# A change to a kernel

A Trainium2 kernel in raw Bass. Each change is traced through the code before it is run; then its result is given, and at the end why.

## The inputs

The reference program's inputs, by name, type and shape:

~~~text
x: float32 [6250, 256]
src: int32 [100000]
dst: int32 [100000]
edge_weight: float32 [100000]
L0_gnn_eps: float32 [1]
L0_gnn_W1: float32 [256, 256]
L0_gnn_b1: float32 [256]
L0_gnn_g1: float32 [256]
L0_gnn_be1: float32 [256]
L0_gnn_W2: float32 [256, 256]
L0_gnn_b2: float32 [256]
L0_gnn_g2: float32 [256]
L0_gnn_be2: float32 [256]
L0_ffn_Wr: float32 [256, 8]
L0_ffn_br: float32 [8]
L0_ffn_ln_g: float32 [8, 256]
L0_ffn_ln_b: float32 [8, 256]
L0_ffn_W1: float32 [8, 256, 1024]
L0_ffn_b1: float32 [8, 1024]
L0_ffn_W2: float32 [8, 1024, 256]
L0_ffn_b2: float32 [8, 256]
L1_gnn_c1_w1: float32 [256, 256]
L1_gnn_c1_b1: float32 [256]
L1_gnn_c1_w2: float32 [256, 256]
L1_gnn_c1_b2: float32 [256]
L1_gnn_c1_g: float32 [256]
L1_gnn_c1_b: float32 [256]
L1_gnn_bn1_g: float32 [256]
L1_gnn_bn1_b: float32 [256]
L1_gnn_c2_w1: float32 [256, 256]
L1_gnn_c2_b1: float32 [256]
L1_gnn_c2_w2: float32 [256, 256]
L1_gnn_c2_b2: float32 [256]
L1_gnn_c2_g: float32 [256]
L1_gnn_c2_b: float32 [256]
L1_gnn_bn2_g: float32 [256]
L1_gnn_bn2_b: float32 [256]
L1_ffn_sW1: float32 [256, 256]
L1_ffn_sb1: float32 [256]
L1_ffn_sW2: float32 [256, 128]
L1_ffn_sb2: float32 [128]
L1_ffn_sW3: float32 [128, 256]
L1_ffn_sb3: float32 [256]
L1_ffn_eW1: float32 [4, 256, 128]
L1_ffn_eb1: float32 [4, 128]
L1_ffn_eW2: float32 [4, 128, 64]
L1_ffn_eb2: float32 [4, 64]
L1_ffn_eW3: float32 [4, 64, 256]
L1_ffn_eb3: float32 [4, 256]
L1_ffn_gW: float32 [256, 4]
L1_ffn_gb: float32 [4]
~~~

## The kernel

This version passes the check below. Parts that the changes do not touch are left out, as marked.

~~~python
from contextlib import ExitStack
import numpy as np
import concourse.bass as bass
from concourse import mybir
F32 = mybir.dt.float32
I32 = mybir.dt.int32
I16 = mybir.dt.int16
BF16 = mybir.dt.bfloat16
ALU = mybir.AluOpType
ACT = mybir.ActivationFunctionType
AX = mybir.AxisListType
P = 128
N = 6250
D = 256
KD = D // P
NB = 50
FULL = N // P
REST = N - FULL * P
BLK = 2 * P
NJ = NB // 2
LAST = N - (NJ - 1) * BLK
EDGES = 100000
SRC, DST, WEIGHT = range(3)
EPT = 784
G = 4
# ... lines 26 to 28 left out
RING = 7
# ... lines 30 to 32 left out
COPIES = 3
# ... lines 34 to 45 left out
COLS = SPARE // P
# ... lines 47 to 50 left out
def take(eng, sem, n=1):
    eng.wait_ge(sem, n)
    eng.sem_inc(sem, -n)
def chain(eng, ins, sem):
    ins.then_inc(sem, 1)
    take(eng, sem)
# ... lines 57 to 61 left out
        def sb(what, shape, dt=F32):
            return ctx.enter_context(nc.sbuf_tensor(f"{tag}_{what}", shape, dt))
        def sem(what):
            used.append(nc.alloc_semaphore(f"{tag}_{what}"))
            return used[-1]
# ... lines 67 to 72 left out
def carve(area, start, shape):
    size = int(np.prod(shape))
    v = area[:, start:start + size]
    if len(shape) == 2:
        v = v.rearrange("p (a b) -> p a b", b=shape[1])
    if len(shape) == 3:
        v = v.rearrange("p (a b c) -> p a b c", b=shape[1], c=shape[2])
    return v
# ... lines 81 to 85 left out
        af = flat(c.A)
# ... lines 87 to 91 left out
        at = 3 * size + ZERO
# ... lines 93 to 100 left out
        pads, consts, spare_made, floats, made, v = (sem(n) for n in ("pads", "consts", "spare_made", "floats", "made", "v"))
        list_turned, list_copied, edges_asked = sem("list_turned"), sem("list_copied"), sem("edges_asked")
# ... lines 103 to 229 left out
def scattered_sum(nc, c, a):
# ... lines 231 to 233 left out
    def run(block, sb, sem):
        tf = flat(c.T)
        msg = carve(tf, 0, (LR * G, D))
        at = MSG + LR * GE // 2
# ... lines 238 to 249 left out
        v, small = sem("v"), sem("small")
# ... lines 251 to 408 left out
        def _(dve):
# ... lines 410 to 423 left out
            def pick(g, s, key):
                take(dve, pick_free[s])
                for j in range(G):
                    ins = ts(picks[s][:, j, :], c.iota[:], key(j), c.edges[:, WEIGHT, bass.ds(g * G + j, 1)], ALU.is_equal, ALU.mult)
# ... lines 428 to 489 left out
def finish_stats(dve, act_go, act_done, c, v, at=slice(0, NB)):
    begin_stats(dve, act_go, c, v, at)
    finish_roots(dve, act_done, c, v, at)
def norm_block(act, c, out, j):
    for q in range(2):
        t = j * 2 + q
        ins = act.activation(out[:, q, :], tile_at(c.X, t), ACT.Identity,
# ... lines 497 to 504 left out
def segment_sum(nc, c, edges, take_from, add_to, ranges, next_slot, next_w):
    def run(block, sb, sem):
# ... lines 507 to 533 left out
        def _(act):
# ... lines 535 to 538 left out
            def scale(q, h):
                act.wait_ge(landed[h], q * (16 * G) + 16 * G)
                for j in range(G):
                    m = msg[:, h * G + j, :]
                    ins = act.activation(m, m, ACT.Identity, scale=edge[:, h, WEIGHT, j:j + 1])
# ... lines 544 to 573 left out
        def _(dve):
            def matrices(h, skip, s):
                cols = c.iota[:][:, None, :].to_broadcast([P, G, P])
                keys = edge[:, h, add_to, :][:, :, None].to_broadcast([P, G, P])
                if skip is None:
                    ins = dve.tensor_tensor(hot[:, s], cols, keys, ALU.is_equal)
                else:
                    ins = dve.scalar_tensor_tensor(hot[:, s], cols, c.first[:, bass.ds(skip, 1)], keys, ALU.add, ALU.is_equal)
# ... lines 582 to 595 left out
            with dve.Fori(0, NG // RING) as q:
                last = None
                for h in range(RING):
# ... lines 599 to 602 left out
                    last = (h, *node_tiles(mybir.EngineType.DVE, q * RING + h))
                finish(*last)
    stage(nc, run, "segment_sum")
def blocks(eng, body):
# ... lines 607 to 630 left out
def pair(sem, name):
    return [sem(f"{name}{s}") for s in range(2)]
def cols_block(c, j):
    return c.T[:, :, bass.ds(j * BLK, BLK)]
def pcols(c, name, n=KD, skip=0):
    at = c.pat[name][0] + skip
    return c.pcol[:, at:at + n]
def turn_to_cols(pe, c, row, turn):
    for s in range(2):
        for k in range(KD):
            mm = pe.transpose(turn[:, k * BLK + s * P:k * BLK + (s + 1) * P], row[:, s, k * P:(k + 1) * P], c.ident[:])
    return mm
def store_cols(act, c, j, src, bias):
    for m in range(KD):
        ins = act.activation(c.T[:, m, bass.ds(j * BLK, BLK)], src[:, m * BLK:(m + 1) * BLK], ACT.Identity,
                             bias=bias[:, m:m + 1])
    return ins
def apply_affine(act, c, out, src, func):
    for m in range(KD):
        ins = act.activation(out[:, m, :], src[:, m, :], func, bias=c.affine[:, 1, m:m + 1], scale=c.affine[:, 0, m:m + 1])
# ... lines 651 to 657 left out
def stats_blocks(dve, c, stats, stored):
    def one(j, n):
        take(dve, stored)
        for m in range(KD):
            ins = dve.bn_stats(stats[:, m, bass.ds(j, 1), :].rearrange("p a s -> p (a s)"), c.T[:, m, bass.ds(j * BLK, n)])
# ... lines 663 to 676 left out
def summed_product(nc, c, w, w_ready, bias, gamma, beta):
    CH = 2
    NC = -(-NJ // CH)
    RC = 4 if COPIES == 3 else 3
    def run(block, sb, sem):
        row = [sb(f"row{s}", [P, 2, D]) for s in range(2)]
        stats, agg = sb("stats", [P, KD, NJ, 6]), sb("agg", [P, KD, 2])
        grown = sb("grown", [P, NB])
        part = [carve(flat(c.A), r * COPIES * CH * BLK * KD, (COPIES, CH * BLK * KD)) for r in range(RC)]
        turn, out = c.ps[0:2], c.ps[2:4]
# ... lines 687 to 706 left out
        def _(act):
            def copy(j):
                s = j % 2
                take(act, turned[s])
                act.sem_inc(row_free[s], 1)
                if j % CH == CH - 1:
                    act.sem_inc(part_free[j // CH % RC], 1)
                act.copy(cols_block(c, j), turn[s][:].rearrange("p (k n) -> p k n", k=KD)).then_inc(in_t, 1)
# ... lines 715 to 727 left out
        def _(pe):
            def turn_sum(j):
                s, last = j % 2, part_of(j)[:, COPIES - 1, :]
# ... lines 731 to 809 left out
def norm_product(nc, c, w, w_ready, bias, gamma, beta):
    def run(block, sb, sem):
# ... lines 812 to 814 left out
        normed, prod, out_free = sem("normed"), pair(sem, "prod"), pair(sem, "out_free")
# ... lines 816 to 830 left out
        def _(dve):
            stat = stats_blocks(dve, c, stats, stored)
            def store(j, s, n=BLK):
                take(dve, prod[s])
                for m in range(KD):
                    ins = dve.tensor_scalar(c.T[:, m, bass.ds(j * BLK, BLK)], out[s][:, m * BLK:(m + 1) * BLK],
# ... lines 837 to 867 left out
def norm_to_rows(nc, c, residual):
    def run(block, sb, sem):
        col = [sb(f"col{s}", [P, KD, BLK]) for s in range(2)]
        sum_ = [sb(f"sum{s}", [P, 2, D]) for s in range(2)]
        turn = c.ps[0:2]
# ... lines 873 to 916 left out
def message_rows(nc, c, w, w_ready, b_dram, from_x):
    def run(block, sb, sem):
        bias = sb("bias", [P, D])
        col = [sb(f"col{s}", [P, KD, BLK]) for s in range(2)]
        row = [sb(f"row{s}", [P, 2, D]) for s in range(2)]
        rows = c.A
        turn, out = c.ps[0:2], c.ps[2:4]
        w_in, v, go, done, kept, stored = (sem(n) for n in ("w_in", "v", "go", "done", "kept", "stored"))
        h_out, stats_ready, row_free = sem("h_out"), sem("stats_ready"), pair(sem, "row_free")
        row_ready, turned, col_ready, col_free = (pair(sem, n) for n in ("row_ready", "turned", "col_ready", "col_free"))
        prod, out_free, added = pair(sem, "prod"), pair(sem, "out_free"), sem("added")
        @block.sync
        def _(sp):
            sp.dma_start(bias[:], b_dram[None, :].to_broadcast([P, D])).then_inc(w_in, 16)
# ... lines 931 to 937 left out
        def _(act):
            if from_x:
                root(act, go, done, c.rstd)
                take(act, stats_ready)
                def norm(j, s):
                    take(act, row_free[s])
                    norm_block(act, c, row[s], j).then_inc(row_ready[s], 1)
            else:
                def norm(j, s):
                    take(act, col_free[s])
                    apply_affine(act, c, col[s], cols_block(c, j), ACT.Relu).then_inc(col_ready[s], 1)
# ... lines 949 to 954 left out
        def _(pe):
            def turn_rows(s):
                take(pe, row_ready[s])
                turn_to_cols(pe, c, row[s], turn[s]).then_inc(turned[s], 1)
# ... lines 959 to 972 left out
        def _(dve):
            def copy(s):
                take(dve, turned[s])
                take(dve, col_free[s])
                dve.sem_inc(row_free[s], 1)
                dve.tensor_copy(col[s][:], turn[s][:].rearrange("p (k n) -> p k n", k=KD)).then_inc(col_ready[s], 1)
# ... lines 979 to 1003 left out
def router(nc, c, a, wr_name, br_name, ne, moe):
    HB, HR = 5, 3
    XC = 10
    def run(block, sb, sem):
        wr, br = sb("wr", [P, KD, ne]), sb("br", [P, ne])
        row = [sb(f"row{s}", [P, 2, D]) for s in range(2)]
# ... lines 1010 to 1012 left out
        logit, prob, eid, cand, pick1, pick2 = (carve(work, i * n3, (NB, ne)) for i in range(6))
        small = [carve(work, 6 * n3 + i * NB, (NB,)) for i in range(12)]
        top, total, p1, p2, first, q1, q2 = small[:7]
        tot, cum, cum2, pos = (carve(work, 3600 + i * n3, (NB, ne)) for i in range(4))
        turn, lg = c.ps[0:2], c.ps[2:4]
        w_in, v, go, done, mlp_in = (sem(n) for n in ("w_in", "v", "go", "done", "mlp_in"))
        row_ready, turned, col_ready, col_free, lg_ready = (pair(sem, n) for n in ("row_ready", "turned", "col_ready", "col_free", "lg_ready"))
        iota_done, exp_go, exp_done, kept = (sem(n) for n in ("iota_done", "exp_go", "exp_done", "kept"))
        rank_go, rank_done = sem("rank_go"), sem("rank_done")
        in_t, stats_ready, row_free = sem("in_t"), sem("stats_ready"), pair(sem, "row_free")
# ... lines 1023 to 1028 left out
        slots = sb("slots", [P, COLS]) if moe else None
# ... lines 1030 to 1034 left out
        scale2_ready, x_ready, x_out = sem("scale2_ready"), sem("x_ready"), sem("x_out")
        end, endi = sb("end", [P, E8]), sb("endi", [P, E8], I32)
        base, end_last = sb("base", [P, E8]), sb("end_last", [P, 1])
# ... lines 1038 to 1040 left out
        def _(sp):
            sp.dma_start(wr[:], a[wr_name].rearrange("(k p) n -> p k n", p=P)).then_inc(w_in, 16)
            sp.dma_start(br[:], a[br_name][None, :].to_broadcast([P, ne])).then_inc(w_in, 16)
            sp.wait_ge(w_in, 32)
            if moe:
                tokens = c.xn_dram.rearrange("(p t) d -> p (t d)", t=NB)
                for q in range(NB // XC):
                    sp.wait_ge(x_ready, q + 1)
# ... lines 1049 to 1055 left out
            else:
                loads, _ = mlp_weights(c, a)
                for view, source in loads:
                    sp.dma_start(view, source).then_inc(mlp_in, 16)
                sp.wait_ge(mlp_in, 16 * len(loads))
# ... lines 1061 to 1075 left out
        def _(act):
# ... lines 1077 to 1080 left out
            def norm(j, s):
                take(act, row_free[s])
                norm_block(act, c, row[s], j).then_inc(row_ready[s], 1)
# ... lines 1084 to 1092 left out
            act.activation(prob, logit, ACT.Exp).then_inc(exp_done, 1)
            if moe:
                act.wait_ge(scale2_ready, 1)
                for t in range(NB):
                    ins = act.activation(c.A[:, t, :], c.X[:, t, :], ACT.Identity,
                                         bias=shift2[:, t:t + 1], scale=scale2[:, t:t + 1])
                    if t % XC == XC - 1:
                        ins.then_inc(x_ready, 1)
# ... lines 1101 to 1105 left out
        def _(pe):
            def turn_rows(s):
                take(pe, row_ready[s])
                turn_to_cols(pe, c, row[s], turn[s]).then_inc(turned[s], 1)
            def logits(j, s):
# ... lines 1111 to 1115 left out
                mm.then_inc(lg_ready[s], 1)
            pe.wait_ge(w_in, 32)
            ahead(pe, turn_rows, logits)
            if moe:
                take(pe, rank_go)
                pe.matmul(c.ps[4][:, 0:n3], c.upper[:], cand.rearrange("p t e -> p (t e)"), start=True, stop=True)
                pe.matmul(c.ps[5][:, 0:n3], c.ones[:], cand.rearrange("p t e -> p (t e)"), start=True, stop=True).then_inc(rank_done, 1)
# ... lines 1123 to 1131 left out
        def _(dve):
# ... lines 1133 to 1143 left out
            def copy(s):
                take(dve, turned[s])
                dve.sem_inc(row_free[s], 1)
                if not moe:
                    take(dve, col_free[s])
                chain(dve, dve.tensor_copy(col[s][:], turn[s][:].rearrange("p (k n) -> p k n", k=KD)), v)
                dve.sem_inc(col_ready[s], 1)
                if not moe:
                    dve.sem_inc(in_t, 1)
            def read(j, s):
                take(dve, lg_ready[s])
                for q in range(2):
                    tt(logit[:, bass.ds(j * 2 + q, 1), :].rearrange("p t e -> p (t e)"),
                       lg[s][:, q * ne:(q + 1) * ne], br[:], ALU.add).then_inc(v, 1)
# ... lines 1158 to 1168 left out
            tt(logit, logit, bcast(top, ne), ALU.subtract).then_inc(exp_go, 1)
# ... lines 1170 to 1204 left out
            tt(cand, pick1, pick2, ALU.add).then_inc(rank_go, 1)
# ... lines 1206 to 1209 left out
            step = 1
# ... lines 1211 to 1246 left out
            for q in range(n2 // HB):
# ... lines 1248 to 1251 left out
                for u in range(HB):
                    n = q * HB + u
                    ins = ts(hot_tile[r][:, u, :], tiles[:], both(column)[:, n:n + 1], both(value)[:, n:n + 1], ALU.is_equal, ALU.mult)
                ins.then_inc(hot_ready[r], 1)
# ... lines 1256 to 1263 left out
            ts(over[:], full[:], float(SPARE + TOKEN_ROWS), -float(TOKEN_ROWS), ALU.is_ge, ALU.mult).then_inc(v, 1)
# ... lines 1265 to 1269 left out
def expert_ffn(nc, c, a):
    SLOTS = SLOTS_FFN
    LOADS = 4 * 16
    last_step = lambda eng: eng.value_load(c.last_step[0:1, 0:1], min_val=STEPS_MIN - 1, max_val=MT // SLOTS - 1)
    def run(block, sb, sem):
        tf, af = flat(c.T), flat(c.A)
# ... lines 1276 to 1286 left out
        turn, ph, py = c.ps[0], c.ps[1:3], c.ps[3:5]
        slots = lambda name: [sem(f"{name}{s}") for s in range(SLOTS)]
# ... lines 1289 to 1294 left out
        def _(sp):
            def load(i, s):
# ... lines 1297 to 1301 left out
                sp.dma_start(b2[s], one(a["L0_ffn_b2"]).to_broadcast([P, D])).then_inc(slot_in[s], 16)
# ... lines 1303 to 1311 left out
        def _(pool):
# ... lines 1313 to 1324 left out
            last = last_step(pool)
# ... lines 1326 to 1333 left out
            for s in range(SLOTS):
                pool.wait_ge(y_out[s], last * 32 + 32)
# ... lines 1336 to 1346 left out
        def _(pe):
            def turn_x(q, s):
                pe.wait_ge(rows_in[s], q * 32 + 32)
                turn_to_cols(pe, c, xs[s], turn).then_inc(turned, 1)
# ... lines 1351 to 1371 left out
            last = last_step(pe)
# ... lines 1373 to 1378 left out
        def _(dve):
# ... lines 1380 to 1408 left out
            last = last_step(dve)
# ... lines 1410 to 1418 left out
def combine_message(nc, c, w, w_ready, b_dram):
    PARTS = ((0, 6), (6, 16), (16, 26), (26, 38), (38, 50))
    WIDE = 12
    def run(block, sb, sem):
        bias, one = sb("bias", [P, D]), sb("one", [P, P], BF16)
        pieces, left, third, part = sb("pieces", [P, 2, D], BF16), sb("left", [P, D]), sb("third", [P, D], BF16), sb("part", [P, D])
# ... lines 1425 to 1427 left out
        row = [sb(f"row{s}", [P, 2, D]) for s in range(2)]
        turn, out = c.ps[0:2], c.ps[2:4]
        b_in, v, go, done, stored, h_out = (sem(n) for n in ("b_in", "v", "go", "done", "stored", "h_out"))
        y_in, y_free, stats_ready = pair(sem, "y_in"), pair(sem, "y_free"), [sem(f"stats_ready{n}") for n in range(len(PARTS))]
        row_ready, turned, col_ready, row_free, col_free = (pair(sem, n) for n in ("row_ready", "turned", "col_ready", "row_free", "col_free"))
        prod, out_free, one_made = pair(sem, "prod"), pair(sem, "out_free"), sem("one_made")
        made = sem("made")
        @block.sync
        def _(sp):
# ... lines 1437 to 1443 left out
            sp.dma_start(bias[:], b_dram[None, :].to_broadcast([P, D])).then_inc(b_in, 16)
# ... lines 1445 to 1453 left out
        def _(pool):
            tt, ts = pool.tensor_tensor, pool.tensor_scalar
            for n in range(3):
                ts(mask[:, n:n + 1], c.node[:, 0:1], float(n * 32), None, ALU.is_equal).then_inc(made, 1)
            pool.memset(one[:], 1.0).then_inc(made, 1)
# ... lines 1459 to 1461 left out
            tt(left[:], bias[:], third[:], ALU.subtract).then_inc(made, 1)
            ts(part[:], third[:], mask[:, 0:1], None, ALU.mult).then_inc(made, 1)
            take(pool, made, 2)
            chain(pool, pool.tensor_copy(third[:], left[:]), made)
            tt(left[:], left[:], third[:], ALU.subtract).then_inc(made, 1)
            ts(bias[:], third[:], mask[:, 1:2], None, ALU.mult).then_inc(made, 1)
            take(pool, made, 2)
            tt(part[:], part[:], bias[:], ALU.add).then_inc(made, 1)
            ts(left[:], left[:], mask[:, 2:3], None, ALU.mult).then_inc(made, 1)
            take(pool, made, 2)
            chain(pool, tt(part[:], part[:], left[:], ALU.add), made)
            for q in range(2):
                pool.tensor_copy(pieces[:, q, :], part[:]).then_inc(one_made, 1)
        @block.scalar
        def _(act):
            def normed(j):
# ... lines 1478 to 1484 left out
                norm_block(act, c, row[s], j).then_inc(row_ready[s], 1)
            def turn_copy(j):
# ... lines 1487 to 1491 left out
                act.copy(col[s][:], turn[s][:].rearrange("p (k n) -> p k n", k=KD)).then_inc(col_ready[s], 1)
# ... lines 1493 to 1508 left out
        def _(pe):
            def turn_rows(j):
                s = j % 2
                take(pe, row_ready[s])
                turn_to_cols(pe, c, row[s], turn[s]).then_inc(turned[s], 1)
# ... lines 1514 to 1532 left out
        def _(dve):
# ... lines 1534 to 1537 left out
            for n, (lo, hi) in enumerate(PARTS):
                r = n % 2
                take(dve, y_in[r], 32)
                for k in range(2):
                    for t in range(lo, hi):
                        ins = dve.scalar_tensor_tensor(c.X[:, t, :], y[r][:, k, (t - lo) * D:(t - lo + 1) * D], c.pick[:, t, k:k + 1],
                                                       c.X[:, t, :], ALU.mult, ALU.add)
                    chain(dve, ins, v)
# ... lines 1546 to 1552 left out
                begin_stats(dve, go, c, v, slice(lo, hi))
                if n == 0 or n == len(PARTS) - 1:
                    close(n)
    stage(nc, run, "combine_message")
SH2, EN, EH1, EH2 = 128, 4, 128, 64
EP = EN // 2
def mlp_weights(c, a):
    af = flat(c.A)
# ... lines 1561 to 1612 stand in the diff
        def _(sp):
            sp.dma_start(wr[:], a["L1_ffn_gW"].rearrange("(k p) n -> p k n", p=P)).then_inc(w_in, 16)
# ... lines 1615 to 1620 stand in the diff
                             c.X[:, j * 2:j * 2 + 2, :]).then_inc(written, 16)
            sp.wait_ge(stored, NJ)
            sp.dma_start(out_dram[FULL * P:N, :], c.X[0:REST, FULL, :]).then_inc(written, 16)
            sp.wait_ge(written, 16 * NJ)
            sp.wait_ge(w_in, 32)
            sp.wait_ge(mlp_in, 16 * len(loads))
        @block.gpsimd
# ... lines 1628 to 1643 stand in the diff
                        t = b * 2 + q
# ... lines 1645 to 1650 stand in the diff
                if b is None:
                    return
                s = b % 2
                if b >= 2:
                    take(act, sum_free[s])
                norm_block(act, c, sum_[s], b).then_inc(residual_ready[s], 1)
                if b >= 2:
                    take(act, cols_free[s])
# ... lines 1659 to 1670 stand in the diff
            def first_exp(w):
                take(act, exp_go)
                act.activation(prob[:, 0:w, :], prob[:, 0:w, :], ACT.Exp).then_inc(exp_done, 1)
            def second_exp(w):
                take(act, exp_go)
                for q in small[5:7]:
                    act.activation(q[:, 0:w], q[:, 0:w], ACT.Exp).then_inc(exp_done, 1)
            def upper():
                take(act, up_ready)
                b, e = pcols(c, "L1_ffn_sb1"), pcols(c, "L1_ffn_eb1", EN)
                for m in range(KD):
                    act.activation(h1[:, m, :], up[0][:, m * BLK:(m + 1) * BLK], ACT.Relu, bias=b[:, m:m + 1])
                for i in range(EN):
                    ins = act.activation(e1[:, i, :], up[1 + i // 2][:, i % 2 * BLK:(i % 2 + 1) * BLK], ACT.Relu, bias=e[:, i:i + 1])
                ins.then_inc(up_done, 1)
            def lower():
                take(act, low_ready)
                b, e = pcols(c, "L1_ffn_sb2", 1), pcols(c, "L1_ffn_eb2", EP)
# ... lines 1689 to 1710 stand in the diff
                    i = j - lo
                    adds, steps = tail_slot(p, i)
                    ahead_adds, _ = tail_slot(p, i + 1) if j + 1 < hi else tail_slot(p + 1, 0)
                    topping = i == hi - lo - 1 and p < last
                    w = 2 * (TAIL_PARTS[p + 1][1] - TAIL_PARTS[p + 1][0]) if p < last else 0
                    lower()
                    if topping:
                        if p + 2 <= last:
                            part_root(p + 2)
                        first_exp(w)
                    step(*steps("A"))
                    rows_ahead(adds("D"))
                    if j + 1 < NJ:
                        upper()
                    if topping:
# ... lines 1726 to 1735 stand in the diff
                if b is None:
                    return
                s = b % 2
                take(pe, cols_ready[s])
                take(pe, six_free)
                for q in range(2):
                    for k in range(KD):
                        mm = pe.transpose(six[:, q * D + k * P:q * D + (k + 1) * P], col[s][:, k, q * P:(q + 1) * P], c.ident[:])
                mm.then_inc(turned, 1)
# ... lines 1745 to 1762 stand in the diff
                for m in range(KD):
                    for k in range(KD):
                        pe.matmul(up[0][:, m * BLK:(m + 1) * BLK], sw1[:, k, m * P:(m + 1) * P], x[:, k, :],
                                  start=(k == 0), stop=(k == KD - 1))
            def upper_experts(j):
                x = cols_block(c, j)
                for i in range(EN):
                    for k in range(KD):
# ... lines 1771 to 1803 stand in the diff
                    mm.then_inc(res_ready, 1)
# ... lines 1805 to 1825 stand in the diff
                        upper_experts(j + 1)
                    step(*steps("B"))
                    third(0)
                    step(*steps("E"))
# ... lines 1830 to 1836 stand in the diff
        @block.vector
        def _(dve):
            tt = dve.tensor_tensor
            top, total, p1, p2, first, q1, q2 = small
            def rows_added(b):
                if b is None:
                    return
                s, x = b % 2, c.X[:, b * 2:b * 2 + 2, :]
                take(dve, residual_ready[s])
                take(dve, turned)
                dve.sem_inc(cols_free[s], 1)
                chain(dve, tt(sum_[s][:], sum_[s][:], six[:].rearrange("p (t d) -> p t d", t=2), ALU.add), v_dve)
                dve.sem_inc(six_free, 1)
                chain(dve, dve.scalar_tensor_tensor(x, sum_[s][:], 0.0, x, ALU.max, ALU.add), v_dve)
                dve.sem_inc(sum_free[s], 1)
                for q in range(2):
                    stat_tile(dve, c, b * 2 + q)
# ... lines 1854 to 1860 stand in the diff
                lo, hi = TAIL_PARTS[p]
                dve.drain().then_inc(v_dve, 1)
                take(dve, v_dve)
                begin_stats(dve, go, c, v_dve, slice(lo * 2, hi * 2))
            def roots(p):
                lo, hi = TAIL_PARTS[p]
                finish_roots(dve, done, c, v_dve, slice(lo * 2, hi * 2))
                dve.sem_inc(normed, 1)
            def maxima(p):
                lo, hi = TAIL_PARTS[p]
                w = 2 * (hi - lo)
                here = logit[:, lo * 2:hi * 2, :]
                chain(dve, dve.tensor_reduce(top[:, 0:w], here, AX.X, ALU.max), v_dve)
                tt(prob[:, 0:w, :], here, bcast(top[:, 0:w], ne), ALU.subtract).then_inc(exp_go, 1)
            def choices(p):
                w = 2 * (TAIL_PARTS[p][1] - TAIL_PARTS[p][0])
# ... lines 1877 to 1890 left out
                tt(q1[:, 0:w], p1[:, 0:w], p1[:, 0:w], ALU.subtract).then_inc(v_dve, 1)
                tt(q2[:, 0:w], p2[:, 0:w], p1[:, 0:w], ALU.subtract).then_inc(v_dve, 1)
                take(dve, v_dve, 2)
                dve.sem_inc(exp_go, 1)
            def gates(p):
                lo, hi = TAIL_PARTS[p]
# ... lines 1897 to 1899 left out
                chain(dve, tt(t, q1[:, 0:w], q2[:, 0:w], ALU.add), v_dve)
                chain(dve, dve.reciprocal(t, t), v_dve)
                for pick, q in ((pick1, q1), (pick2, q2)):
                    chain(dve, tt(q[:, 0:w], q[:, 0:w], t, ALU.mult), v_dve)
                    chain(dve, tt(pick[:, 0:w, :], pick[:, 0:w, :], bcast(q[:, 0:w], ne), ALU.mult), v_dve)
                chain(dve, tt(c.gate[:, lo * 2:hi * 2, 0:ne], pick1[:, 0:w, :], pick2[:, 0:w, :], ALU.add), v_dve)
                dve.sem_inc(gated, 1)
            def gate_hidden():
                take(dve, low_done)
                take(dve, wide_ready)
                e = e2.rearrange("p u n -> p (u n)")
                tt(e, e, wide[:], ALU.mult).then_inc(e2_ready, 1)
# ... lines 1912 to 1934 stand in the diff
                for j in range(lo, hi):
                    i = j - lo
                    adds, steps = tail_slot(p, i)
                    gate_hidden()
                    if i == hi - lo - 1 and p < last:
                        choices(p + 1)
                        gates(p + 1)
                        if p + 2 <= last:
                            roots(p + 2)
                    rows_added(adds("A"))
                    for at in "ABE":
                        step(*steps(at))
                    result(j)
                    step(*steps("C"))
                    rows_added(adds("D"))
                    step(*steps("D"))
                    if i == hi - lo - 2 and p < last:
                        maxima(p + 1)
                        if p + 2 <= last:
                            sums(p + 2)
    stage(nc, run, "last_rows_and_mlp")
def build(nc, a, out_dram):
    c = Chip()
    c.pat = {}
    at = 0
# ... lines 1960 to 1967 left out
    for name, at, rows in (("L0_ffn_ln_g", P, KD * E8), ("L0_ffn_ln_b", P + KD * E8, KD * E8),
                           ("L0_ffn_b1", P + 2 * KD * E8, KH * E8)):
# ... lines 1970 to 1977 left out
    with ExitStack() as ctx:
        def sb(name, shape, dt=F32):
            return ctx.enter_context(nc.sbuf_tensor(name, shape, dt))
        c.X, c.A = sb("X", [P, NB, D]), sb("A", [P, NB, D])
# ... lines 1982 to 1984 left out
        c.ident, c.upper, c.ones = (sb(n, [P, P]) for n in ("ident", "upper", "ones"))
# ... lines 1986 to 1996 left out
        c.gate, c.pick = sb("gate", [P, NB, 5]), sb("pick", [P, NB, 2])
# ... lines 1998 to 2001 left out
        c.ps = [ctx.enter_context(nc.psum_tensor(f"bank{i}", [P, 512], F32)) for i in range(8)]
# ... lines 2003 to 2032 left out
~~~

## The check

Each version is built for the chip and then run in the instruction-level simulator with its race detector on. The run must end, and the outputs must be finite and agree with the reference within bounds. A version can fail by a data race, a semaphore race, a deadlock, NaN or inf, wrong values, a read of memory that it has not written, or a refusal by the build. The simulator fills memory that was never written with NaN and refuses most reads of bytes that still belong to an earlier tile.

## Change 1, to the kernel above

~~~diff
--- before.py
+++ after.py
@@ -1561,52 +1561,57 @@
     sw1, sw2, sw3 = carve(af, 0, (KD, D)), carve(af, 512, (KD, SH2)), carve(af, 768, (D,))
     ew1 = carve(af, 1024, (EN, KD, EH1))
     ew2, ew3 = carve(af, 2048, (EN, EH2)), carve(af, 2304, (EP, D))
-    b3 = carve(af, 2816, (D,))[0:EN + 1]
     loads = [(sw1, a["L1_ffn_sW1"].rearrange("(k p) n -> p k n", p=P)),
              (sw2, a["L1_ffn_sW2"].rearrange("(k p) n -> p k n", p=P)),
              (sw3, a["L1_ffn_sW3"]),
-             (ew2, a["L1_ffn_eW2"].rearrange("e h g -> h e g")),
-             (b3[0:EN], a["L1_ffn_eb3"]), (b3[EN:EN + 1], a["L1_ffn_sb3"][None, :])]
+             (ew2, a["L1_ffn_eW2"].rearrange("e h g -> h e g"))]
     loads += [(ew3[:, u], a["L1_ffn_eW3"][2 * u:2 * u + 2].rearrange("v g o -> (v g) o")) for u in range(EP)]
     loads += [(ew1[:, e], a["L1_ffn_eW1"][e].rearrange("(k p) h -> p k h", p=P)) for e in range(EN)]
-    return loads, (sw1, sw2, sw3, ew1, ew2, ew3, b3)
-TAIL_PARTS = ((0, 4), (4, 8), (8, 12), (12, 16), (16, 20), (20, NJ))
+    return loads, (sw1, sw2, sw3, ew1, ew2, ew3)
+TAIL_PARTS = ((0, 4), (4, 9), (9, 15), (15, 23), (23, NJ))
 POINTS = ("A", "B", "E", "C", "D")
 def tail_slot(p, i):
     blocks_of = lambda n: range(*TAIL_PARTS[n]) if n < len(TAIL_PARTS) else range(0)
-    adds = dict(zip([(u, at) for u in range(3) for at in "AD"], blocks_of(p + 2)))
-    steps = dict(zip([(u, at) for u in range(3) for at in POINTS],
+    slots = range(len(blocks_of(p)) - 1)
+    adds = dict(zip([(u, at) for u in slots for at in "AD"], blocks_of(p + 2)))
+    steps = dict(zip([(u, at) for u in slots for at in POINTS],
                      [(kind, b) for b in blocks_of(p + 1) for kind in ("turn", "logits", "list")]))
     return (lambda at: adds.get((i, at))), (lambda at: steps.get((i, at), ("", 0)))
 def last_rows_and_mlp(nc, c, a, out_dram):
-    ne, W = EN, 2 * (NJ - TAIL_PARTS[-1][0])
+    ne, W = EN, 2 * max(hi - lo for lo, hi in TAIL_PARTS)
     def run(block, sb, sem):
         af = flat(c.A)
-        loads, (sw1, sw2, sw3, ew1, ew2, ew3, b3) = mlp_weights(c, a)
-        gate_col = carve(af, 3328, (BLK,))[0:EN + 1]
-        spread = carve(af, 3584, (EP, P))[0:EN + 1]
-        lists = carve(af, 3840, (BLK,))[0:ne]
+        loads, (sw1, sw2, sw3, ew1, ew2, ew3) = mlp_weights(c, a)
+        bias3 = [carve(af, 2816 + e * D, (D,)) for e in range(EN + 1)]
+        lists = [sb(f"lists{s}", [ne, BLK])[:] for s in range(2)]
         h1, e1 = carve(af, 4096, (KD, BLK)), carve(af, 4608, (EN, BLK))
         h2, e2 = carve(af, 5632, (BLK,)), carve(af, 6144, (EP, BLK))
         sum_ = [carve(af, 7424 + s * 2 * D, (2, D)) for s in range(2)]
         row = [carve(af, 8448 + s * 2 * D, (2, D)) for s in range(2)]
         col = [carve(af, 9472 + s * KD * BLK, (KD, BLK)) for s in range(2)]
+        part = [carve(af, 11200 + s * 2 * D, (2, D)) for s in range(2)]
         logit = carve(af, 10496, (NB, ne))
-        prob, cand, pick1, pick2, eid = (carve(af, 10700 + i * W * ne, (W, ne)) for i in range(5))
-        small = [carve(af, 11000 + i * W, (W,)) for i in range(7)]
+        prob, cand, pick1, pick2, eid = (carve(af, 6656 + i * W * ne, (W, ne)) for i in range(5))
+        small = [carve(af, 7000 + i * W, (W,)) for i in range(7)]
         wr, br = sb("wr", [P, KD, ne]), sb("br", [P, ne])
         up, low, wide, six, seven = c.ps[0:3], c.ps[3:5], c.ps[5], c.ps[6], c.ps[7]
-        lg, turned_list = seven[0:ne, 0:BLK], seven[:, BLK:BLK + 2 * ne]
+        head = TAIL_PARTS[0][1]
+        turn_at = lambda b: up[2] if b < head and b % 2 else seven
+        lg_at = lambda b: (up[0] if b < head else seven)[0:ne, 0:BLK]
+        list_at = lambda b: (up[1] if b < head else seven)[:, BLK:BLK + 2 * ne]
         w_in, mlp_in, v, v_dve, made = (sem(n) for n in ("w_in", "mlp_in", "v", "v_dve", "made"))
         residual_ready, sum_free, cols_ready, cols_free = (pair(sem, n) for n in ("residual_ready", "sum_free", "cols_ready", "cols_free"))
         turned, six_free, res_ready = sem("turned"), sem("six_free"), sem("res_ready")
         go, done, normed = sem("go"), sem("done"), sem("normed")
         row_ready, row_free = pair(sem, "row_ready"), pair(sem, "row_free")
-        back, x_ready, lg_ready, list_ready, list_turned, list_read = (
-            sem(n) for n in ("back", "x_ready", "lg_ready", "list_ready", "list_turned", "list_read"))
+        back, x_ready = pair(sem, "back"), pair(sem, "x_ready")
+        lg_ready, list_ready, list_turned, list_read = (sem(n) for n in ("lg_ready", "list_ready", "list_turned", "list_read"))
+        bias_in, biased, pv = sem("bias_in"), sem("biased"), sem("pv")
         exp_go, exp_done, gated = sem("exp_go"), sem("exp_done"), sem("gated")
         up_ready, up_done, low_ready, low_done = (sem(n) for n in ("up_ready", "up_done", "low_ready", "low_done"))
-        gate_turned, gate_copied, wide_ready, e2_ready = (sem(n) for n in ("gate_turned", "gate_copied", "wide_ready", "e2_ready"))
+        gate_rows = carve(af, 12224, (2, EP * P))
+        gate_spread = sem("gate_spread")
+        wide_ready, e2_ready = sem("wide_ready"), sem("e2_ready")
         stored, written = sem("stored"), sem("written")
         last = len(TAIL_PARTS) - 1
         @block.sync
@@ -1615,6 +1620,9 @@
             sp.dma_start(br[:], a["L1_ffn_gb"][None, :].to_broadcast([P, ne])).then_inc(w_in, 16)
             for view, source in loads:
                 sp.dma_start(view, source).then_inc(mlp_in, 16)
+            for e in range(EN):
+                sp.dma_start(bias3[e], a["L1_ffn_eb3"][e:e + 1, :].to_broadcast([P, D])).then_inc(bias_in, 16)
+            sp.dma_start(bias3[EN], a["L1_ffn_sb3"][None, :].to_broadcast([P, D])).then_inc(bias_in, 16)
             for j in range(NJ - 1):
                 sp.wait_ge(stored, j + 1)
                 sp.dma_start(out_dram[j * BLK:(j + 1) * BLK, :].rearrange("(t p) d -> p t d", p=P),
@@ -1628,16 +1636,9 @@
         def _(pool):
             pool.iota(eid, pattern=[[0, W], [1, ne]], base=0, channel_multiplier=0,
                       allow_small_or_imprecise_dtypes=True).then_inc(made, 1)
-            pool.memset(spread, 1.0).then_inc(v, 1)
-            pool.wait_ge(v, 1)
-            pool.affine_select(out=spread, in_=spread, compare_op=ALU.is_ge, fill=0.0,
-                               base=0, pattern=[[P, EP], [1, P]], channel_multiplier=-EH2).then_inc(v, 1)
-            pool.wait_ge(v, 2)
-            pool.affine_select(out=spread, in_=spread, compare_op=ALU.is_ge, fill=0.0,
-                               base=EH2 - 1, pattern=[[-P, EP], [-1, P]], channel_multiplier=EH2).then_inc(made, 1)
-            for p, (lo, hi) in enumerate(TAIL_PARTS):
+            def normalise(p):
                 pool.wait_ge(normed, p + 1)
-                for b in range(lo, hi):
+                for b in range(*TAIL_PARTS[p]):
                     if b >= 2:
                         take(pool, row_free[b % 2])
                     for q in range(2):
@@ -1645,6 +1646,30 @@
                         ins = pool.tensor_scalar(row[b % 2][:, q, :], c.X[:, t, :], c.rstd[:, t:t + 1], c.shift[:, t:t + 1],
                                                  ALU.mult, ALU.add)
                     ins.then_inc(row_ready[b % 2], 1)
+            def add_bias(p):
+                pool.wait_ge(gated, p + 1)
+                for b in range(*TAIL_PARTS[p]):
+                    for e in range(ne):
+                        for q in range(2):
+                            t = b * 2 + q
+                            pool.tensor_scalar(part[e % 2][:, q, :], bias3[e], c.gate[:, t, e:e + 1], None, ALU.mult).then_inc(pv, 1)
+                        take(pool, pv, 2 if e == 0 else 3)
+                        x = c.X[:, b * 2:b * 2 + 2, :]
+                        ins = pool.tensor_tensor(x, x, part[e % 2], ALU.add)
+                        if e < ne - 1:
+                            ins.then_inc(pv, 1)
+                    ins.then_inc(biased, 1)
+            normalise(0)
+            pool.wait_ge(bias_in, 16 * (EN + 1))
+            for e in range(EN):
+                pool.tensor_tensor(bias3[e], bias3[e], bias3[EN], ALU.add).then_inc(pv, 1)
+            take(pool, pv, EN)
+            normalise(1)
+            add_bias(0)
+            for p in range(1, len(TAIL_PARTS)):
+                if p + 1 <= last:
+                    normalise(p + 1)
+                add_bias(p)
         @block.scalar
         def _(act):
             def rows_ahead(b):
@@ -1659,12 +1684,12 @@
                 apply_affine(act, c, col[s], cols_block(c, b), ACT.Identity).then_inc(cols_ready[s], 1)
             def step(kind, b):
                 if kind == "turn":
-                    take(act, back)
+                    take(act, back[b % 2])
                     act.sem_inc(row_free[b % 2], 1)
-                    act.copy(cols_block(c, b), seven[:].rearrange("p (k n) -> p k n", k=KD)).then_inc(x_ready, 1)
+                    act.copy(cols_block(c, b), turn_at(b)[:].rearrange("p (k n) -> p k n", k=KD)).then_inc(x_ready[b % 2], 1)
                 if kind == "logits":
                     take(act, lg_ready)
-                    act.copy(lists, lg).then_inc(list_ready, 1)
+                    act.copy(lists[b % 2], lg_at(b)).then_inc(list_ready, 1)
             def part_root(p):
                 lo, hi = TAIL_PARTS[p]
                 root(act, go, done, c.rstd[:, lo * 2:hi * 2])
@@ -1689,22 +1714,29 @@
                 for u in range(EP):
                     act.activation(e2[:, u, :], low[1][:, u * BLK:(u + 1) * BLK], ACT.Relu, bias=e[:, u:u + 1])
                 act.activation(h2, low[0][:, 0:BLK], ACT.Relu, bias=b).then_inc(low_done, 1)
-            def gate_to_col():
-                take(act, gate_turned)
-                act.copy(gate_col, low[0][0:EN + 1, BLK:2 * BLK]).then_inc(gate_copied, 1)
+            def spread_gates(j):
+                for n, (lo, hi) in enumerate(TAIL_PARTS):
+                    if lo == j:
+                        act.wait_ge(gated, n + 1)
+                act.copy(gate_rows.rearrange("p q (e h) -> p q e h", h=EH2),
+                         c.gate[:, j * 2:j * 2 + 2, 0:ne][:, :, :, None].to_broadcast([P, 2, ne, EH2])).then_inc(gate_spread, 1)
             w0 = 2 * (TAIL_PARTS[0][1] - TAIL_PARTS[0][0])
             for b in range(*TAIL_PARTS[0]):
                 rows_ahead(b)
             part_root(0)
-            for b0, b1 in zip(range(*TAIL_PARTS[0]), range(*TAIL_PARTS[1])):
-                rows_ahead(b1)
-                step("turn", b0)
-                step("logits", b0)
+            step("turn", 0)
+            for b in range(1, head + 1):
+                rows_ahead(TAIL_PARTS[1][0] + b - 1)
+                if b < head:
+                    step("turn", b)
+                step("logits", b - 1)
             first_exp(w0)
             upper()
             second_exp(w0)
+            for b in range(TAIL_PARTS[1][0] + head, TAIL_PARTS[1][1]):
+                rows_ahead(b)
             part_root(1)
-            gate_to_col()
+            spread_gates(0)
             rows_ahead(tail_slot(0, 0)[0]("A"))
             for p, (lo, hi) in enumerate(TAIL_PARTS):
                 for j in range(lo, hi):
@@ -1726,10 +1758,10 @@
                         second_exp(w)
                     for at in "BEC":
                         step(*steps(at))
-                    if j + 1 < NJ:
-                        gate_to_col()
                     rows_ahead(ahead_adds("A"))
                     step(*steps("D"))
+                    if j + 1 < NJ:
+                        spread_gates(j + 1)
         @block.tensor
         def _(pe):
             def rows_back(b):
@@ -1745,18 +1777,20 @@
             def step(kind, b):
                 if kind == "turn":
                     take(pe, row_ready[b % 2])
-                    if b > 0:
+                    if b > head:
                         take(pe, list_read)
-                    turn_to_cols(pe, c, row[b % 2], seven).then_inc(back, 1)
+                    turn_to_cols(pe, c, row[b % 2], turn_at(b)).then_inc(back[b % 2], 1)
                 if kind == "logits":
-                    take(pe, x_ready)
+                    take(pe, x_ready[b % 2])
                     for k in range(KD):
-                        mm = pe.matmul(lg, wr[:, k, :], cols_block(c, b)[:, k, :], start=(k == 0), stop=(k == KD - 1))
+                        mm = pe.matmul(lg_at(b), wr[:, k, :], cols_block(c, b)[:, k, :], start=(k == 0), stop=(k == KD - 1))
                     mm.then_inc(lg_ready, 1)
                 if kind == "list":
                     take(pe, list_ready)
+                    if 0 < b < head:
+                        take(pe, list_read)
                     for q in range(2):
-                        mm = pe.transpose(turned_list[:, q * ne:(q + 1) * ne], lists[:, q * P:(q + 1) * P], c.ident[0:ne, 0:ne])
+                        mm = pe.transpose(list_at(b)[:, q * ne:(q + 1) * ne], lists[b % 2][:, q * P:(q + 1) * P], c.ident[0:ne, 0:ne])
                     mm.then_inc(list_turned, 1)
             def upper_shared(j):
                 x = cols_block(c, j)
@@ -1771,33 +1805,28 @@
                         mm = pe.matmul(up[1 + i // 2][:, i % 2 * BLK:(i % 2 + 1) * BLK], ew1[:, i, k, :], x[:, k, :],
                                        start=(k == 0), stop=(k == KD - 1))
                 mm.then_inc(up_ready, 1)
-            def gates_turned(j):
-                for n, (lo, hi) in enumerate(TAIL_PARTS):
-                    if lo == j:
-                        pe.wait_ge(gated, n + 1)
-                for q in range(2):
-                    mm = pe.transpose(low[0][0:EN + 1, BLK + q * P:BLK + (q + 1) * P], c.gate[:, j * 2 + q, :], c.ident[:])
-                mm.then_inc(gate_turned, 1)
+            def gates_wide():
+                take(pe, gate_spread)
+                for u in range(EP):
+                    for q in range(2):
+                        mm = pe.transpose(wide[:, u * BLK + q * P:u * BLK + (q + 1) * P],
+                                          gate_rows[:, q, u * P:(u + 1) * P], c.ident[:])
+                mm.then_inc(wide_ready, 1)
             def lower():
                 take(pe, up_done)
                 for i in range(EN):
                     half = i % 2 * EH2
                     pe.matmul(low[1][half:half + EH2, i // 2 * BLK:(i // 2 + 1) * BLK], ew2[:, i, :], e1[:, i, :],
                               start=True, stop=True)
-                take(pe, gate_copied)
                 for k in range(KD):
                     mm = pe.matmul(low[0][:, 0:BLK], sw2[:, k, :], h1[:, k, :], start=(k == 0), stop=(k == KD - 1))
                 mm.then_inc(low_ready, 1)
-                for u in range(EP):
-                    mm = pe.matmul(wide[:, u * BLK:(u + 1) * BLK], spread[:, u, :], gate_col, start=True, stop=True)
-                mm.then_inc(wide_ready, 1)
             def third(q):
                 if q == 0:
                     take(pe, six_free)
                     take(pe, e2_ready)
                 at, out = slice(q * P, (q + 1) * P), six[:, q * D:(q + 1) * D]
                 pe.matmul(out, h2[:, at], sw3, start=True, stop=False)
-                pe.matmul(out, gate_col[:, at], b3, start=False, stop=False)
                 for u in range(EP):
                     mm = pe.matmul(out, e2[:, u, at], ew3[:, u, :], start=False, stop=(u == EP - 1))
                 if q == 1:
@@ -1805,21 +1834,26 @@
             pe.wait_ge(w_in, 32)
             for b in range(*TAIL_PARTS[0]):
                 rows_back(b)
-            for b0, b1 in zip(range(*TAIL_PARTS[0]), range(*TAIL_PARTS[1])):
-                rows_back(b1)
-                for kind in ("turn", "logits", "list"):
-                    step(kind, b0)
+            step("turn", 0)
+            for b in range(1, head + 1):
+                rows_back(TAIL_PARTS[1][0] + b - 1)
+                if b < head:
+                    step("turn", b)
+                step("logits", b - 1)
+                step("list", b - 1)
             pe.wait_ge(mlp_in, 16 * len(loads))
-            pe.wait_ge(made, 2)
+            take(pe, list_read)
             upper_shared(0)
             upper_experts(0)
-            gates_turned(0)
+            for b in range(TAIL_PARTS[1][0] + head, TAIL_PARTS[1][1]):
+                rows_back(b)
             lower()
             for p, (lo, hi) in enumerate(TAIL_PARTS):
                 for j in range(lo, hi):
                     adds, steps = tail_slot(p, j - lo)
                     if j + 1 < NJ:
                         upper_shared(j + 1)
+                    gates_wide()
                     rows_back(adds("A"))
                     step(*steps("A"))
                     if j + 1 < NJ:
@@ -1830,7 +1864,6 @@
                     third(1)
                     step(*steps("C"))
                     if j + 1 < NJ:
-                        gates_turned(j + 1)
                         lower()
                     rows_back(adds("D"))
                     step(*steps("D"))
@@ -1854,7 +1887,7 @@
             def step(kind, b):
                 if kind == "list":
                     take(dve, list_turned)
-                    chain(dve, tt(logit[:, b * 2:b * 2 + 2, :], turned_list.rearrange("p (t e) -> p t e", e=ne),
+                    chain(dve, tt(logit[:, b * 2:b * 2 + 2, :], list_at(b).rearrange("p (t e) -> p t e", e=ne),
                                   br[:][:, None, :].to_broadcast([P, 2, ne]), ALU.add), v_dve)
                     dve.sem_inc(list_read, 1)
             def sums(p):
@@ -1912,23 +1945,25 @@
             def result(j):
                 x = c.X[:, j * 2:j * 2 + 2, :]
                 take(dve, res_ready)
+                dve.wait_ge(biased, j + 1)
                 chain(dve, tt(x, x, six[:].rearrange("p (t d) -> p t d", t=2), ALU.add), v_dve)
                 dve.sem_inc(six_free, 1)
                 dve.sem_inc(stored, 1)
-            chain(dve, dve.memset(c.gate[:, :, ne:ne + 1], 1.0), v_dve)
             dve.sem_inc(six_free, 1)
             dve.wait_ge(w_in, 32)
-            dve.wait_ge(made, 2)
+            dve.wait_ge(made, 1)
             for b in range(*TAIL_PARTS[0]):
                 rows_added(b)
             sums(0)
             roots(0)
-            for b0, b1 in zip(range(*TAIL_PARTS[0]), range(*TAIL_PARTS[1])):
-                rows_added(b1)
-                step("list", b0)
+            for b in range(1, head + 1):
+                rows_added(TAIL_PARTS[1][0] + b - 1)
+                step("list", b - 1)
             maxima(0)
             choices(0)
             gates(0)
+            for b in range(TAIL_PARTS[1][0] + head, TAIL_PARTS[1][1]):
+                rows_added(b)
             sums(1)
             roots(1)
             for p, (lo, hi) in enumerate(TAIL_PARTS):
~~~

### Trace

1. The diff, hunk by hunk.
 - `mlp_weights`: `b3` goes.
 - `TAIL_PARTS`: sizes become 4, 5, 6, 8, 2. `tail_slot` uses `len(blocks_of(p)) - 1` slots. `W` becomes 16.
 - Layout: `bias3`, `part`, `gate_rows`, and moved `prob`..`eid` and `small`, all in `c.A`; two `lists` tensors; `turn_at`, `lg_at`, `list_at` over `up[0..2]` and `seven`; `back` and `x_ready` become pairs; new `bias_in`, `biased`, `pv`, `gate_spread`.
 - Sync: five broadcast loads on `bias_in`.
 - Pool: `normalise(p)`, `add_bias(p)` and their order; `spread` goes.
 - Scalar: `step` uses the new places; `spread_gates` replaces `gate_to_col`; new head order.
 - Tensor: `gates_wide` replaces `gates_turned` and the spread matmul; `list_read` takes move; the b3 matmul goes.
 - Vector: `result` waits on `biased`; the gate memset goes; new head order.

2. Layout in `c.A`, which holds NB*D = 12800 columns. `ew3` ends at 2304+512 = 2816. `bias3` takes 2816..4096, and `h1` starts at 4096. `e2` ends at 6656. The five arrays of 64 take 6656..6976, `small` takes 7000..7112, and `sum_` starts at 7424. `row` takes 8448..9472, `col` runs to 10496, and `logit` to 10696. `part` takes 11200..12224 and `gate_rows` takes 12224..12736. No overlap. `lists` adds 2 x 1 KiB per partition; the total cannot be formed.

3. Does `tail_slot` fit every block? p=0: 3 slots give 6 adds for blocks 9..14 and 15 steps for 5 blocks, exact. p=1: 8 adds for 8 blocks, 20 steps for 18. p=2: 10 adds for 2, 25 steps for 24. p=3: 35 steps for 6. Nothing is cut off.

4. Head banks. PE issues turn0 (seven), turn1 (`up[2]`), logits0 (`up[0]`), list0 (`up[1]`), turn2 (seven), and so on. Can turn2 meet ACT's read of turn0? No: `take(pe, x_ready[b % 2])` in logits0 precedes it, and that increment sits on ACT's copy. logits1 follows `take(pe, list_ready)` of list0. list1 follows `if 0 < b < head: take(pe, list_read)`. turn3 into `up[2]` follows x_ready[1]. `upper_shared(0)` and `upper_experts(0)` follow list_ready of block 3 and the extra `take(pe, list_read)`. The `list_read` takes number 3 + 1 + 20 (b=5..24) against 25 increments.

5. `gates_wide`. `gate_rows` is [P, 2, 256] and column e*64+h carries gate e. The transpose puts expert 2u+half at partitions half*64.., the same as `low[1][half:half + EH2, ...]`. Could `wide` be rewritten under DVE? `third(0)` of the previous block took `e2_ready`, so no. Could ACT rewrite `gate_rows` too early? `spread_gates(j+1)` follows `upper()`, whose `up_ready` comes from a matmul behind the transposes. The Trainium skill's TensorE page says matmuls complete in program order, so this closes.

6. Pool bias path. Loads are awaited by `pool.wait_ge(bias_in, 16 * (EN + 1))`, which is 80 for five DMAs, so the full count means all landed. The four adds only read `bias3[EN]`, and `take(pool, pv, EN)` covers them. In `add_bias`, e=0 takes 2; later trips take 3, two products plus the preceding add, which orders the update of x. `part[e % 2]` is reused only after that take. These are SBUF operands, legal for GpSimd.

7. The new wait `dve.wait_ge(biased, j + 1)` in `result`. For j=0 it needs the first increment in `add_bias(0)`. The Pool order is `normalise(1)` and then `add_bias(0)`. Does `normalise(1)` finish without `result(0)`? It handles blocks 4..8 and does `take(pool, row_free[b % 2])` for each.
 - ACT supplies `row_free[0]` at turns 0, 2, 4, 6 and `row_free[1]` at turns 1, 3, 5.
 - Takes on [0] are by blocks 2, 4, 6, 8. Block 8 needs the fourth token, so ACT must reach turn 6.
 - Takes on [1] are by blocks 3, 5, 7, served by turn 5.

8. Where is turn 6? For p=0 the steps are (0,A) turn4, (0,B) logits4, (0,E) list4, (0,C) turn5, (0,D) logits5, (1,A) list5, (1,B) turn6. It falls in j=1, and ACT's `take(act, back[b % 2])` needs PE's turn6 there.

9. Can PE reach j=1 point B while `result(0)` waits? PE in j=0: `upper_shared(1)`, `gates_wide`, `rows_back(9)`, turn4, `upper_experts(1)`, logits4, `third(0)`, list4, `third(1)`, turn5, `lower()`, `rows_back(adds("D"))`. adds for (0,D) is block 10. Following the single `six_free` token:
 - `rows_added(8)` returns it.
 - `rows_back(9)` takes it and `rows_added(9)` at DVE's point A returns it.
 - `third(0)` takes it by `take(pe, six_free)`.
 - Its only return is `dve.sem_inc(six_free, 1)` in `result(0)`, behind the `biased` wait.
 - `rows_back(10)` has `take(pe, six_free)`, so it stops.

10. Is there a spare `six_free` token? Increments are the single one at DVE start, one per `rows_added` and one per `result`. Takes are one per `rows_back` and one per block in `third(0)`. The head pairs them exactly (blocks 0..8), so the pool of tokens is one.

11. Could another route free Pool? `row_free` is raised only by ACT's "turn" step, and ACT's turn6 waits on `back[0]` from PE. DVE is in-order and sits at `biased >= 1`. The cycle is therefore: DVE `result(0)` -> Pool `add_bias(0)` -> Pool `normalise(1)` block 8 -> ACT turn6 -> PE turn6 -> PE `rows_back(10)` -> DVE `result(0)`. With a part of four blocks (4..7), the last need would be turn5, at (0,C), which precedes `rows_back(10)`; the fifth block is what closes the ring.

12. Is anything earlier stuck? The head: `rows_ahead(8)` needs `sum_free[0]` from `rows_added(6)`, and `rows_back(8)` needs `six_free` from `rows_added(7)`. DVE reaches `rows_added(8)` after `gates(0)`, whose exps ACT runs before `rows_ahead(8)`. PE's `upper_experts(0)` precedes its `rows_back(8)`, so ACT's `upper()` passes. The head drains, and the run gets to block 0's result.

13. Weighing. Layout, banks and gate spreading close. The hang follows from counts alone and no timing avoids it; it is met in the first block of the tail loop. A space refusal from the 2 KiB of `lists` is only possible. The forecast is that the simulator stops with DVE, Pool, ACT and PE waiting on each other.

Verdict before the run: it deadlocks (chance of passing: 4 in 100).

### Result

The version deadlocked.

~~~text
DeadlockException: Deadlock detected!
simulate(): machine quiescent with 6 timeline(s) still parked — deadlock:
  Core 0: DVE waits for PL, PL waits for ACT, ACT waits for PE, PE waits for DVE.
  The program has branches, so an instruction said to be still to come may never run.
  Core 0: DVE is stuck at I-16422 (TensorTensor, kernel.py:1949): last_rows_and_mlp13124_biased (Sem148) is 0 and must be >= 1. PL I-13262 (TensorTensor, kernel.py:1658) would add 1, but comes 18 instructions after I-13239, where PL is stuck; 24 more instructions would add to it.
  Core 0: PL is stuck at I-13239 (EventSemaphore, just before kernel.py:1646): last_rows_and_mlp13124_row_free0 (Sem137) is 0 and must be >= 1. ACT I-14006 (EventSemaphore, just before kernel.py:1689) would add 1, but comes 21 instructions after I-13980, where ACT is stuck; 9 more instructions would add to it.
  Core 0: ACT is stuck at I-13980 (EventSemaphore, just before kernel.py:1692): last_rows_and_mlp13124_lg_ready (Sem143) is 0 and must be >= 1. PE I-14825 (Matmult, kernel.py:1786) would add 1, but comes 7 instructions after I-14817, where PE is stuck; 19 more instructions would add to it.
  Core 0: PE is stuck at I-14817 (EventSemaphore, just before kernel.py:1775): last_rows_and_mlp13124_six_free (Sem130) is 0 and must be >= 1. DVE I-16425 (EventSemaphore, just after kernel.py:1949) would add 1, but comes 2 instructions after I-16422, where DVE is stuck; 39 more instructions would add to it.
  ... the rest is left out
~~~

## Trying a fix

Steps 9 to 11 found it: `biased` 0, `row_free0` 0, `six_free` 0. ACT parks one step before turn6, on `lg_ready` for logits5, which PE issues after `rows_back(10)`. Pool's loop repeats the slip; `add_bias(p)` must precede `normalise(p + 1)` for every part.

~~~diff
--- before.py
+++ after.py
@@ -1665,10 +1665,8 @@
                 pool.tensor_tensor(bias3[e], bias3[e], bias3[EN], ALU.add).then_inc(pv, 1)
             take(pool, pv, EN)
-            normalise(1)
-            add_bias(0)
-            for p in range(1, len(TAIL_PARTS)):
+            for p in range(len(TAIL_PARTS)):
+                add_bias(p)
                 if p + 1 <= last:
                     normalise(p + 1)
-                add_bias(p)
         @block.scalar
         def _(act):
~~~

`add_bias(p)` waits only for `gated`, which `gates(p)` raises before `roots(p + 1)` raises the count for `normalise(p + 1)`. The lists behind `gates(p)` need `normalise(p)` and, for p > 0, `add_bias(p - 1)` through the `result` calls ahead of them on DVE, both already done. Thus `result` of part p no longer depends on later turns. Semaphore counts and space stay the same. The risk is a race or wrong value in the tail, which the hang hid; bank, `pv` and `gate_rows` orders close on the printed lines. Chance of passing: 88 in 100.

The patched version passed the check.

The run confirms the cure: with `add_bias(p)` first, the ring is gone; no chip run was made. "for every part" goes too far: `normalise(4)` takes tokens of turns 21 and 22, which lie in part 2's loop, so that swap was not needed. The patch gives up normalising the next part ahead of the bias. "waits only for `gated`" omits the `pv` takes, which Pool itself feeds.

## Why change 1 failed

The rule comes from the code and the message: an in-order stream cannot pass a wait whose increment depends on its own later instructions. Before the change `result` had no wait on Pool, so the token came back. These are plain semaphore waits, so a chip would hang too; the Trainium skill's page on hangs names unsatisfiable semaphore waits as a cause.

The trace in hindsight. Steps 7 to 10 decided it: the fourth `row_free[0]` token, and the single `six_free` token held from `third(0)` to `result(0)`.

Step 6 leaves a case unsaid in "`part[e % 2]` is reused only after that take". The e=3 add reads `part[1]` and raises only `biased`; the next block's e=1 products write `part[1]` after a take of 2 that does not count it. The take of 2 covers that pair all the same, since it waits for the e=0 products, which Pool issues after that add. The patched version keeps these lines and passed.

The space doubt of step 13 is settled: the version built.

To carry over. When an in-order engine gets a new wait, list what the signalling engine must finish first. Check that none of it needs an instruction queued behind that wait, or one on another engine held up by a token that is returned only after the wait.
